# A change to a kernel

A Trainium2 kernel in Tile. Each change is traced through the code before it is run; then its result is given, and at the end why.

## The inputs

The reference program's inputs, by name, type and shape:

~~~text
x: float32 [32, 512, 512]
adj: float32 [32, 512, 512]
L0_gnn_Wq: float32 [512, 512]
L0_gnn_bq: float32 [512]
L0_gnn_Wk: float32 [512, 512]
L0_gnn_bk: float32 [512]
L0_gnn_Wv: float32 [512, 512]
L0_gnn_bv: float32 [512]
L0_gnn_Wo: float32 [512, 512]
L0_gnn_bo: float32 [512]
L0_gnn_gamma: float32 [512]
L0_gnn_beta: float32 [512]
L1_gnn_fc_w: float32 [512, 512]
L1_gnn_fc_b: float32 [512]
L1_gnn_q_w: float32 [1, 512]
L1_gnn_q_b: float32 [1]
L1_gnn_k_w: float32 [1, 512]
L1_gnn_k_b: float32 [1]
~~~

## The kernel

This version passes the check below.

~~~python
from contextlib import ExitStack
import concourse.bass as bass
import concourse.tile as tile
from concourse import mybir
from concourse.bass import ts
from concourse.masks import make_identity
from concourse._compat import with_exitstack
FP = mybir.dt.float32
I32 = mybir.dt.int32
AF = mybir.ActivationFunctionType
ALU = mybir.AluOpType
AX = mybir.AxisListType
PE = mybir.EngineType.PE
P = 128
HEADS = 8
LN_EPS = 1e-5
ADJ_MIN = 1e-8
NEG_INF = -1e9
LEAKY_SLOPE = 0.01
SUM_MIN, SUM_MAX = 1e-17, 1e17
@with_exitstack
def kernel_body(
    ctx: ExitStack,
    tc: tile.TileContext,
    x: bass.AP,
    adj: bass.AP,
    wqT: bass.AP,
    wkT: bass.AP,
    wvT: bass.AP,
    woT: bass.AP,
    fcT: bass.AP,
    bq: bass.AP,
    bk: bass.AP,
    bv: bass.AP,
    bo: bass.AP,
    gamma: bass.AP,
    beta: bass.AP,
    fc_b: bass.AP,
    q_w: bass.AP,
    k_w: bass.AP,
    q_b: bass.AP,
    k_b: bass.AP,
    out: bass.AP,
):
    nc = tc.nc
    B, N, D = x.shape
    DK = D // HEADS
    NC = N // P
    DC = D // P
    NPAIR = HEADS // 2
    SCALE = 1.0 / (DK ** 0.5)
    assert 2 * DK == P and N == 512 and D == 512
    const = ctx.enter_context(tc.tile_pool(name="const", bufs=1))
    nc.scalar.preload_act_table_set("natural_log_exp_and_others")
    ident = const.tile([P, P], FP, name="ident")
    make_identity(nc, ident)
    ones = const.tile([P, P], FP, name="ones")
    nc.gpsimd.memset(ones, 1.0)
    eps = const.tile([P, 1], FP, name="eps")
    nc.gpsimd.memset(eps, LN_EPS)
    seen = const.tile([P, 2 * B + 1], FP, name="seen")
    def load_weight(w, name):
        w_sb = const.tile([P, DC, D], FP, name=name)
        nc.sync.dma_start(out=w_sb, in_=w.rearrange("(c p) o -> p c o", p=P))
        return w_sb
    def load_row(pool, v, name):
        v_sb = pool.tile([P, v.shape[0]], FP, name=name)
        nc.sync.dma_start(out=v_sb, in_=v.partition_broadcast(P))
        return v_sb
    def load_col(pool, v, name):
        v_sb = pool.tile([P, DC], FP, name=name)
        nc.sync.dma_start(out=v_sb, in_=v)
        return v_sb
    def load_b(dst, src):
        nc.sync.dma_start(out=dst, in_=src.rearrange("(c p) d -> p c d", p=P))
    BL = 32
    def load_blocks(dst, src):
        for j in range(P // BL):
            nc.sync.dma_start(
                out=dst[j * BL : (j + 1) * BL, :, :].rearrange("r t (m f) -> r t m f", f=BL),
                in_=src.rearrange("(m r) (t j f) -> j r t m f", r=BL, j=P // BL, f=BL)[j],
            )
    def spread_blocks(dst, src):
        for i in range(P // BL):
            for j in range(P // BL):
                nc.sync.dma_start(
                    out=dst[j * BL : (j + 1) * BL, i, :].rearrange("r (m f) -> r m f", f=BL),
                    in_=src[i * BL : (i + 1) * BL, :, :].rearrange(
                        "r c (t q f) -> q r (c t) f", q=P // BL, f=BL)[j],
                )
    K = {}
    def load_first_constants():
        K["wq"] = load_weight(wqT, "wq")
        K["bq"] = load_col(const, bq, "bq")
        nc.vector.tensor_scalar_mul(K["bq"], K["bq"], SCALE)
        K["wk"] = load_weight(wkT, "wk")
        K["bk"] = load_col(const, bk, "bk")
        K["wv"] = load_weight(wvT, "wv")
    def load_constants():
        K["wo"] = load_weight(woT, "wo")
        K["fc"] = load_weight(fcT, "fc")
        K["bo"] = load_row(const, bo, "bo")
        K["gamma"] = load_row(const, gamma, "gamma")
        K["cc"] = load_row(const, beta, "cc")
        K["q0"] = load_row(const, q_b, "q0")
        K["k0"] = load_row(const, k_b, "k0")
        for name in ("uq", "uk"):
            K[name] = const.tile([P, D], FP, name=name)
    def fold_units(psum, scratch):
        rows, more = scratch
        fcb, qw, kw, junk = (rows[:, i, :] for i in range(4))
        diag = [more[:, 0, :], more[:, 1, :]]
        bvc, gc, bc, part0, part1, col0, col1 = (
            more[:, 2, 4 * i : 4 * i + 4] for i in range(7)
        )
        extra = more[:, 2, 32:34]
        for row, vec in ((fcb, fc_b), (qw, q_w), (kw, k_w)):
            nc.sync.dma_start(out=row, in_=vec.partition_broadcast(P))
        with nc.allow_non_contiguous_dma("three vectors"):
            for col, vec in ((bvc, bv), (gc, gamma), (bc, beta)):
                nc.sync.dma_start(out=col, in_=vec.rearrange("(c p) -> p c", p=P))
        def row_times(col, w, name):
            ps = psum.tile([P, D], FP, tag="m", name=f"ps_{name}")
            for c in range(DC):
                nc.tensor.matmul(
                    ps, col[:, c : c + 1].to_broadcast([P, P]), w[:, c, :],
                    start=(c == 0), stop=(c == DC - 1),
                )
            return ps
        vectors = (
            (qw, col0, part0, diag[0], "uq", K["q0"]),
            (kw, col1, part1, diag[1], "uk", K["k0"]),
        )
        def bias():
            nc.vector.tensor_add(K["bo"], K["bo"], row_times(bvc, K["wo"], "bvwo"))
            for w, col, _, _, _, _ in vectors:
                for c in range(DC):
                    nc.vector.scalar_tensor_tensor(
                        junk, K["fc"][:, c, :], 1.0, w, ALU.mult, ALU.mult,
                        accum_out=col[:, c : c + 1],
                    )
        def offset():
            nc.vector.tensor_add(K["cc"], K["cc"], row_times(bc, K["fc"], "bfc"))
            nc.vector.tensor_add(K["cc"], K["cc"], fcb)
            for w, col, part, dg, _, b0 in vectors:
                nc.vector.tensor_mul(part, col, bc)
                nc.vector.scalar_tensor_tensor(
                    junk, fcb, 1.0, w, ALU.mult, ALU.mult, accum_out=extra[:, 1:2]
                )
                nc.vector.tensor_add(b0, b0, extra[:, 1:2])
                nc.vector.tensor_mul(col, col, gc)
                for c in range(DC):
                    nc.vector.tensor_scalar_mul(dg[:, ts(c, P)], ident, col[:, c : c + 1])
            for c in range(DC):
                nc.vector.tensor_scalar_mul(
                    K["fc"][:, c, :], K["fc"][:, c, :], gc[:, c : c + 1]
                )
        def spread():
            for _, _, part, dg, name, b0 in vectors:
                ps = psum.tile([P, D], FP, tag="m", name=f"ps_{name}")
                nc.tensor.matmul(ps, ones, dg, start=True, stop=True)
                nc.vector.tensor_copy(K[name], ps)
                ps = psum.tile([P, D], FP, tag="m", name=f"ps_{name}_part")
                nc.tensor.matmul(ps[:, :DC], ones, part, start=True, stop=True)
                nc.vector.tensor_reduce(extra[:, 0:1], ps[:, :DC], AX.X, ALU.add)
                nc.vector.tensor_add(b0, b0, extra[:, 0:1])
        return [bias, offset, spread]
    def transpose_units(src, dst, psum, evict, name):
        units = []
        for i in range(4):
            def unit(i=i):
                pt = psum.tile([P, 512], FP, tag="m", name=f"pt_{name}_{i}")
                for c in range(4):
                    nc.tensor.transpose(pt[:, ts(c, P)], src[:, c, ts(i, P)], ident)
                evict(dst[:, i, :], pt)
            units.append(unit)
        return units
    def product(ps, lhs, rhs):
        for i in range(4):
            nc.tensor.matmul(ps, lhs(i), rhs(i), start=(i == 0), stop=(i == 3))
    def v_units(s, psum, name):
        def unit(c):
            pv = psum.tile([P, D], FP, tag="m", name=f"pv_{name}_{c}")
            product(pv, lambda i: s["xT"][:, i, ts(c, P)], lambda i: K["wv"][:, i, :])
            nc.scalar.copy(s["v"][:, c, :], pv)
        return [lambda c=c: unit(c) for c in range(NC)]
    def qk_units(s, p, qT, kT, psum, name):
        def unit(w, b, to, scale, what):
            ps = psum.tile([P, N], FP, tag="m", name=f"p{what}_{name}_{p}")
            product(ps, lambda i: w[:, i, ts(p, P)], lambda i: s["xT"][:, i, :])
            nc.scalar.activation(to, ps, AF.Identity, bias=b[:, p : p + 1], scale=scale)
        return [
            lambda: unit(K["wq"], K["bq"], qT, SCALE, "q"),
            lambda: unit(K["wk"], K["bk"], kT, 1.0, "k"),
        ]
    def wo_units(s, psum, small, name):
        s["mv"] = small.tile([P, NC, 2], FP, tag="mv", name=f"mv_{name}")
        def unit(c):
            n = s["n"][:, c, :]
            pw = psum.tile([P, D], FP, tag="m", name=f"pw_{name}_{c}")
            product(pw, lambda i: s["oT"][i][:, ts(c, P)], lambda i: K["wo"][:, i, :])
            nc.vector.tensor_add(n, pw, n)
            st = small.tile([P, 6], FP, tag="st", name=f"st_{name}_{c}")
            nc.vector.bn_stats(st, n)
            nc.vector.bn_aggr(s["mv"][:, c, :], st)
        return [lambda c=c: unit(c) for c in range(NC)]
    def normalise(s, small, work, name):
        mean, var = s["mv"][:, :, 0], s["mv"][:, :, 1]
        rstd = small.tile([P, NC], FP, tag="rstd", name=f"rstd_{name}")
        t = small.tile([P, NC], FP, tag="rt", name=f"rt_{name}")
        nc.scalar.activation(rstd, var, AF.Ln, bias=eps)
        nc.scalar.activation(rstd, rstd, AF.Exp, scale=-0.5)
        nc.vector.tensor_mul(t, rstd, rstd)
        nc.vector.scalar_tensor_tensor(t, var, LN_EPS, t, ALU.add, ALU.mult)
        nc.vector.tensor_scalar(t, t, -0.5, 1.5, ALU.mult, ALU.add)
        nc.vector.tensor_mul(rstd, rstd, t)
        s["q"] = small.tile([P, NC], FP, tag="q", name=f"q_{name}")
        s["k"] = small.tile([P, NC], FP, tag="k", name=f"k_{name}")
        for c in range(NC):
            n = s["n"][:, c, :]
            nc.vector.tensor_scalar(
                n, n, mean[:, c : c + 1], rstd[:, c : c + 1], ALU.subtract, ALU.mult
            )
            for u, to in ((K["uk"], s["k"]), (K["uq"], s["q"])):
                junk = work.tile([P, D], FP, tag="junk", name=f"junk_{name}_{c}")
                nc.vector.scalar_tensor_tensor(
                    junk, n, 1.0, u, ALU.mult, ALU.mult, accum_out=to[:, c : c + 1]
                )
        nc.vector.tensor_scalar_add(s["k"], s["k"], K["k0"])
        nc.vector.tensor_scalar_add(s["q"], s["q"], K["q0"])
    def spread_k(s, work, dram, name):
        d = dram.tile([NC, P], FP, tag="dk", name=f"dk_{name}")
        with nc.allow_non_contiguous_dma("one column per tile of rows"):
            nc.sync.dma_start(out=d.rearrange("c p -> p c"), in_=s["k"])
        s["kb"] = work.tile([P, NC, P], FP, tag="kb", name=f"kb_{name}")
        nc.sync.dma_start(
            out=s["kb"], in_=d.unsqueeze(0).to_broadcast([P, NC, P])
        )
    def weigh(s, small, name):
        kb = s["kb"].rearrange("p c m -> p (c m)")
        e = s["e"]
        nc.vector.tensor_scalar(e, e, 1.0, -NEG_INF, ALU.subtract, ALU.mult)
        s["r"] = small.tile([P, NC], FP, tag="r", name=f"r_{name}")
        for c in range(NC):
            ec = e[:, c, :]
            nc.vector.scalar_tensor_tensor(ec, kb, s["q"][:, c : c + 1], ec, ALU.add, ALU.add)
            nc.vector.scalar_tensor_tensor(ec, ec, LEAKY_SLOPE, ec, ALU.mult, ALU.max)
            nm = small.tile([P, 1], FP, tag="nm", name=f"nm_{name}_{c}")
            nc.vector.tensor_reduce(nm, ec, AX.X, ALU.max, negate=True)
            nc.scalar.activation(ec, ec, AF.Exp, bias=nm, accum_out=s["r"][:, c : c + 1])
        nc.vector.reciprocal(s["r"], s["r"])
    def residual(s):
        def over(row):
            return row.unsqueeze(1).to_broadcast([P, NC, D])
        nc.vector.tensor_mul(s["yb"], s["n"], over(K["gamma"]))
        nc.vector.tensor_add(s["yb"], s["yb"], over(K["cc"]))
    def z_units(s, psum, name):
        def unit(d):
            pz = psum.tile([P, N], FP, tag="m", name=f"pz_{name}_{d}")
            product(pz, lambda i: s["n"][:, i, ts(d, P)], lambda i: s["eT"][:, i, :])
            nc.scalar.copy(s["zT"][:, d, :], pz)
        return [lambda d=d: unit(d) for d in range(DC)]
    def out_units(s, dst, psum, work, name):
        def unit(c):
            pg = psum.tile([P, D], FP, tag="m", name=f"pg_{name}_{c}")
            product(pg, lambda i: s["zT"][:, i, ts(c, P)], lambda i: K["fc"][:, i, :])
            o = work.tile([P, D], FP, tag="o", name=f"o_{name}_{c}", bufs=2)
            nc.scalar.activation(o, pg, AF.Copy, scale=s["r"][:, c : c + 1])
            nc.vector.tensor_add(o, o, s["yb"][:, c, :])
            nc.sync.dma_start(out=dst[ts(c, P), :], in_=o)
        return [lambda c=c: unit(c) for c in range(NC)]
    def fast(ctx):
        io = ctx.enter_context(tc.tile_pool(name="io", bufs=1))
        act = ctx.enter_context(tc.tile_pool(name="act", bufs=1))
        small = ctx.enter_context(tc.tile_pool(name="small", bufs=4))
        ps_s = ctx.enter_context(tc.tile_pool(name="ps_s", bufs=2, space=bass.MemoryType.PSUM))
        ps_o = ctx.enter_context(tc.tile_pool(name="ps_o", bufs=1, space=bass.MemoryType.PSUM))
        ps_m = ctx.enter_context(tc.tile_pool(name="ps_m", bufs=3, space=bass.MemoryType.PSUM))
        dram = ctx.enter_context(tc.tile_pool(name="dram", bufs=2, space=bass.MemoryType.DRAM))
        S = [dict() for _ in range(B)]
        def load_x(b):
            s = S[b]
            if b == 0:
                s["n"] = act.tile([P, NC, D], FP, tag="n", name=f"n_{b}")
                load_b(s["n"], x[b])
            else:
                s["x"] = io.tile([P, DC, N], FP, tag="x", name=f"x_{b}")
                load_blocks(s["x"], x[b])
        def load_a(b):
            s = S[b]
            s["a"] = io.tile([P, NC, N], FP, tag="a", name=f"a_{b}")
            load_blocks(s["a"], adj[b])
        def load_again(b):
            s = S[b]
            if b == B - 1:
                s["n"] = io.tile([P, NC, D], FP, tag="x", name=f"n_{b}")
            elif b > 0:
                s["n"] = act.tile([P, NC, D], FP, tag="n", name=f"n_{b}")
            if b > 0:
                load_b(s["n"], x[b])
            if b < B - 1:
                s["e"] = act.tile([P, NC, N], FP, tag="L1", name=f"e_{b}", bufs=2)
                load_b(s["e"], adj[b])
            for c in range(NC):
                nc.gpsimd.tensor_add(s["n"][:, c, :], s["n"][:, c, :], K["bo"])
        def load_last_e():
            s = S[B - 1]
            s["e"] = io.tile([P, NC, N], FP, tag="a", name=f"e_{B - 1}")
            load_b(s["e"], adj[B - 1])
        def transposes(dst, src):
            return [
                lambda c=c: nc.vector.transpose(dst[:, c, :], src[:, c, :]) for c in range(4)
            ]
        def xT(b):
            s = S[b]
            s["xT"] = act.tile([P, DC, N], FP, tag="xT", name=f"xT_{b}")
            if b == 0:
                return transpose_units(s["n"], s["xT"], ps_m, nc.scalar.copy, f"x_{b}")
            return transposes(s["xT"], s["x"])
        def cT(b):
            s = S[b]
            s["cT"] = act.tile([P, NC, N], FP, tag="cT", name=f"cT_{b}", bufs=2)
            return transposes(s["cT"], s["a"])
        def v(b):
            s = S[b]
            s["v"] = act.tile([P, NC, D], FP, tag="v", name=f"v_{b}", bufs=2)
            return v_units(s, ps_m, b)
        def qk(b, p):
            s = S[b]
            s["qT", p] = act.tile([P, N], FP, tag="qT", name=f"qT_{b}_{p}", bufs=2)
            s["kT", p] = act.tile([P, N], FP, tag="kT", name=f"kT_{b}_{p}", bufs=2)
            return qk_units(s, p, s["qT", p], s["kT", p], ps_m, b)
        def score(b, p, kc):
            s = S[b]
            sc = ps_s.tile([P, 2, N], FP, tag="s", name=f"sc_{b}_{p}_{kc}")
            for j in range(2):
                rows = slice(j * DK, (j + 1) * DK)
                nc.tensor.matmul(
                    sc[:, j, :], s["kT", p][rows, ts(kc, P)], s["qT", p][rows, :],
                    start=True, stop=True,
                )
            at = act.tile([P, 2, N], FP, tag="at", name=f"at_{b}_{p}_{kc}", bufs=6)
            nc.scalar.activation(at, sc, AF.Exp)
            nc.vector.scalar_tensor_tensor(
                at, s["cT"][:, kc, :].unsqueeze(1).to_broadcast([P, 2, N]), ADJ_MIN, at,
                ALU.max, ALU.mult,
            )
            s["at", p, kc] = at
        def first_sum(b, p):
            s = S[b]
            s["as", p] = act.tile([P, 2, N], FP, tag="as", name=f"as_{b}_{p}", bufs=2)
            nc.vector.tensor_add(s["as", p], s["at", p, 0], s["at", p, 1])
        def last_sums(b, p):
            s = S[b]
            for kc in range(2, NC):
                nc.vector.tensor_add(s["as", p], s["as", p], s["at", p, kc])
        def values(b, p):
            s = S[b]
            s.setdefault("oT", [None] * NPAIR)
            def part(half):
                if half == 0:
                    s["po", p] = ps_o.tile([P, N], FP, tag="po", name=f"po_{b}_{p}")
                for kc in (2 * half, 2 * half + 1):
                    for j in range(2):
                        h = 2 * p + j
                        nc.tensor.matmul(
                            s["po", p][j * DK : (j + 1) * DK, :],
                            s["v"][:, kc, h * DK : (h + 1) * DK],
                            s["at", p, kc][:, j, :],
                            start=(kc == 0), stop=(kc == NC - 1),
                        )
                if half == 1:
                    s["oT"][p] = act.tile([P, N], FP, tag="oT", name=f"oT_{b}_{p}", bufs=6)
                    nc.scalar.copy(s["oT"][p], s["po", p])
            return [lambda: part(0), lambda: part(1)]
        def divide(b, p):
            s = S[b]
            ps = ps_m.tile([P, N], FP, tag="m", name=f"ps_{b}_{p}")
            for h in range(4):
                nc.tensor.matmul(
                    ps[h * BL : (h + 1) * BL, :], ones[:, :BL], s["as", p + h // 2][:, h % 2, :],
                    start=True, stop=True,
                )
            r = act.tile([P, N], FP, tag="r", name=f"r_{b}_{p}", bufs=1)
            nc.scalar.copy(r, ps)
            m = 4 * N // P
            d0 = dram.tile([4, N], FP, tag="d0", name=f"d0_{b}_{p}")
            nc.sync.dma_start(out=d0, in_=r.rearrange("(h r) n -> h r n", r=BL)[:, 0, :])
            c = small.tile([P, 2, m], FP, tag="c", name=f"c_{b}_{p}")
            nc.sync.dma_start(out=c[:, 0, :], in_=d0.rearrange("h (a m) -> (h a) m", m=m))
            i = 2 * b + p // 2
            nc.vector.tensor_scalar(c[:, 1, :], c[:, 0, :], SUM_MAX, None, ALU.is_le)
            nc.vector.scalar_tensor_tensor(
                c[:, 1, :], c[:, 0, :], SUM_MIN, c[:, 1, :], ALU.is_ge, ALU.mult,
                accum_out=seen[:, i : i + 1],
            )
            nc.vector.reciprocal(c[:, 0, :], c[:, 0, :])
            d1 = dram.tile([P, m], FP, tag="d1", name=f"d1_{b}_{p}")
            nc.sync.dma_start(out=d1, in_=c[:, 0, :])
            s["R", p] = act.tile([P, 2, N], FP, tag="R", name=f"R_{b}_{p}")
            d1 = d1.rearrange("(k j a) m -> j k (a m)", k=2, j=2)
            for j in range(2):
                nc.sync.dma_start(
                    out=s["R", p][j * DK : (j + 1) * DK, :, :],
                    in_=d1[j].unsqueeze(0).to_broadcast([DK, 2, N]),
                )
        def scale(b, p):
            s = S[b]
            for k in range(2):
                oT = s["oT"][p + k]
                nc.vector.tensor_mul(oT, oT, s["R", p][:, k, :])
        def divide_here(b, p):
            s = S[b]
            ps = ps_m.tile([P, N], FP, tag="m", name=f"ps_{b}_{p}")
            for j in range(2):
                nc.tensor.matmul(
                    ps[j * DK : (j + 1) * DK, :], ones[:, :DK], s["as", p][:, j, :],
                    start=True, stop=True,
                )
            i = 2 * B - 1 + p % 2
            r = act.tile([P, N], FP, tag="r", name=f"rs_{b}_{p}", bufs=1)
            R = act.tile([P, 2, N], FP, tag="R", name=f"t_{b}_{p}")
            t, junk = R[:, 0, :], R[:, 1, :]
            nc.scalar.activation(r, ps, AF.Ln)
            nc.scalar.activation(r, r, AF.Exp, scale=-1.0)
            nc.vector.tensor_mul(t, ps, r)
            nc.vector.scalar_tensor_tensor(
                junk, ps, SUM_MAX, t, ALU.is_le, ALU.mult, accum_out=seen[:, i : i + 1]
            )
            nc.vector.scalar_tensor_tensor(t, t, 2.0, r, ALU.subtract, ALU.mult)
            oT = s["oT"][p]
            nc.vector.scalar_tensor_tensor(oT, oT, -1.0, t, ALU.mult, ALU.mult)
        def z(b):
            s = S[b]
            s["zT"] = act.tile([P, DC, N], FP, tag="L1", name=f"zT_{b}", bufs=2)
            return z_units(s, ps_m, b)
        def eT(b):
            s = S[b]
            s["eT"] = act.tile([P, NC, N], FP, tag="L1", name=f"eT_{b}", bufs=2)
            if b == B - 1:
                return transpose_units(s["e"], s["eT"], ps_m, nc.scalar.copy, f"e_{b}")
            eP = s["eP"].rearrange("p q (c t f) -> p t c q f", c=NC, f=BL)
            return [lambda t=t: nc.vector.transpose(
                s["eT"][:, t, :].rearrange("p (c q f) -> p c q f", c=NC, f=BL), eP[:, t]
            ) for t in range(NC)]
        def find_range():
            low = const.tile([P, 2], FP, name="low")
            g = seen[:, : 2 * B - 1]
            nc.vector.tensor_scalar(g, g, 4 * N // P - 0.5, None, ALU.is_ge)
            nc.vector.tensor_reduce(low[:, 0:1], g, AX.X, ALU.min)
            t = seen[:, 2 * B - 1 :]
            nc.vector.tensor_scalar_add(t, t, -float(N))
            nc.vector.tensor_mul(t, t, t)
            nc.vector.tensor_scalar(t, t, 0.25, None, ALU.is_le)
            nc.vector.tensor_reduce(low[:, 1:2], t, AX.X, ALU.min)
            pf = ps_m.tile([P, 512], FP, tag="m", name="pf")
            nc.tensor.transpose(pf[:2, :P], low, ident)
            least = const.tile([2, 1], FP, name="least")
            nc.vector.tensor_reduce(least, pf[:2, :P], AX.X, ALU.min)
            one = ps_m.tile([P, 512], FP, tag="m", name="one")
            nc.tensor.transpose(one[:1, :2], least, ident[:2, :2])
            bad = const.tile([1, 1], FP, name="bad")
            nc.vector.tensor_reduce(bad, one[:1, :2], AX.X, ALU.min)
            flag = const.tile([1, 1], I32, name="flag")
            nc.vector.tensor_scalar(flag, bad, -1.0, 1.0, ALU.mult, ALU.add)
            return flag
        def slot(b, p):
            nonlocal rest
            last, nxt = b - 1, b + 1
            def between(long, short):
                n, m, units = len(long), len(short), []
                for i, u in enumerate(long):
                    units.append(u)
                    units += short[i * m // n : (i + 1) * m // n]
                return units
            behind = None
            if p == 0:
                one = []
                if last >= 0:
                    one = values(last, 3) + [lambda: divide(last, 2)]
                    behind = lambda: scale(last, 2)
                two = qk(b, 1)
                three = []
                if b >= 2:
                    two = between(two, eT(b - 2))
                    three = z(b - 2)
            if p == 1:
                one = values(b, 0)
                two = qk(b, 2)
                three = wo_units(S[last], ps_m, small, last) if last >= 0 else [bias]
            if p == 2:
                if last >= 0:
                    normalise(S[last], small, act, last)
                    spread_k(S[last], act, dram, last)
                one = values(b, 1) + [lambda: divide(b, 0)]
                behind = lambda: scale(b, 0)
                two = qk(b, 3)
                three = []
                if b >= 2:
                    three = out_units(S[b - 2], out[b - 2], ps_m, act, b - 2)
                if nxt < B:
                    three = between(three, xT(nxt)) if three else xT(nxt)
                if b == 0:
                    three = [offset] + three
                if b == B - 1 and b >= 2:
                    three, rest = three[:2], three[2:]
            if p == 3:
                one = values(b, 2)
                if b == B - 1:
                    one = one + [lambda: divide_here(b, 2)]
                two = qk(nxt, 0) if nxt < B else []
                if last >= 0:
                    two = two[:1] + [lambda: layer1(last)] + two[1:]
                if b == 0:
                    two = two + [spread]
                if b == B - 1 and b >= 2:
                    two = rest + two
                if nxt < B:
                    two = between(two, cT(nxt))
                three = v(nxt) if nxt < B else []
            for kc in (0, 1):
                score(b, p, kc)
            for u in one:
                u()
            for kc in (2, 3):
                score(b, p, kc)
            for u in two[:1]:
                u()
            first_sum(b, p)
            for u in two[1:]:
                u()
            if behind:
                behind()
            for u in three:
                u()
            last_sums(b, p)
        def layer1(b):
            s = S[b]
            weigh(s, small, b)
            if b < B - 1:
                s["eP"] = io.tile([P, NC, N], FP, tag="a", name=f"eP_{b}")
                spread_blocks(s["eP"], s["e"])
            s["yb"] = act.tile([P, NC, D], FP, tag="yb", name=f"yb_{b}")
            residual(s)
        load_x(0)
        load_first_constants()
        load_a(0)
        load_constants()
        for u in xT(0) + qk(0, 0) + v(0) + cT(0):
            u()
        bias, offset, spread = fold_units(
            ps_m,
            (
                act.tile([P, 4, 512], FP, tag="L1", name="fold_rows", bufs=2),
                act.tile([P, 4, 512], FP, tag="yb", name="fold_more"),
            ),
        )
        rest = []
        for b in range(B):
            for p in range(NPAIR):
                if p == 0 and b + 1 < B:
                    load_x(b + 1)
                if p == 1 and b + 1 < B:
                    load_a(b + 1)
                if p == 1 and b >= 1:
                    load_again(b - 1)
                slot(b, p)
        last = B - 1
        load_again(last)
        for u in values(last, 3) + [lambda: divide_here(last, 3)]:
            u()
        for u in wo_units(S[last], ps_m, small, last):
            u()
        normalise(S[last], small, act, last)
        spread_k(S[last], act, dram, last)
        if last >= 1:
            for u in eT(last - 1) + [load_last_e] + z(last - 1):
                u()
        layer1(last)
        if last >= 1:
            for u in out_units(S[last - 1], out[last - 1], ps_m, act, last - 1):
                u()
        for u in eT(last):
            u()
        flag = find_range()
        for u in z(last) + out_units(S[last], out[last], ps_m, act, last):
            u()
        return flag
    def general(ctx, b):
        act = ctx.enter_context(tc.tile_pool(name="g_act", bufs=1))
        small = ctx.enter_context(tc.tile_pool(name="g_small", bufs=2))
        ps_s = ctx.enter_context(tc.tile_pool(name="g_ps_s", bufs=1, space=bass.MemoryType.PSUM))
        ps_m = ctx.enter_context(tc.tile_pool(name="g_ps_m", bufs=2, space=bass.MemoryType.PSUM))
        dram = ctx.enter_context(tc.tile_pool(name="g_dram", bufs=1, space=bass.MemoryType.DRAM))
        def tile3(name):
            return act.tile([P, 4, 512], FP, name=f"g_{name}")
        def of(t):
            return t[bass.ds(b, 1)].rearrange("o n d -> (o n) d")
        s = {k: tile3(k) for k in ("n", "a", "e", "xT", "v", "yb", "eT", "zT")}
        load_b(s["n"], of(x))
        load_b(s["a"], of(adj))
        load_b(s["e"], of(adj))
        units = transpose_units(s["n"], s["xT"], ps_m, nc.scalar.copy, "gx")
        units += v_units(s, ps_m, "g")
        for u in units:
            u()
        for c in range(NC):
            nc.gpsimd.tensor_add(s["n"][:, c, :], s["n"][:, c, :], K["bo"])
        s["oT"] = []
        for p in range(NPAIR):
            qT = act.tile([P, N], FP, tag="qT", name=f"g_qT_{p}")
            kT = act.tile([P, N], FP, tag="kT", name=f"g_kT_{p}")
            for u in qk_units(s, p, qT, kT, ps_m, "g"):
                u()
            att = act.tile([P, 2, NC, N], FP, tag="att", name=f"g_att_{p}")
            for c in range(NC):
                sc = ps_s.tile([P, 2, N], FP, tag="s", name=f"g_sc_{p}_{c}")
                for j in range(2):
                    rows = slice(j * DK, (j + 1) * DK)
                    nc.tensor.matmul(
                        sc[:, j, :], qT[rows, ts(c, P)], kT[rows, :], start=True, stop=True
                    )
                nmax = small.tile([P, 2], FP, tag="nmax", name=f"g_nmax_{p}_{c}")
                nc.vector.tensor_reduce(nmax, sc, AX.X, ALU.max, negate=True)
                rsum = small.tile([P, 2], FP, tag="rsum", name=f"g_rsum_{p}_{c}")
                for j in range(2):
                    at = att[:, j, c, :]
                    nc.scalar.activation(at, sc[:, j, :], AF.Exp, bias=nmax[:, j : j + 1])
                    nc.vector.scalar_tensor_tensor(
                        at, s["a"][:, c, :], ADJ_MIN, at, ALU.max, ALU.mult,
                        accum_out=rsum[:, j : j + 1],
                    )
                nc.vector.reciprocal(rsum, rsum)
                for j in range(2):
                    at = att[:, j, c, :]
                    nc.vector.tensor_scalar_mul(at, at, rsum[:, j : j + 1])
            po = ps_m.tile([P, N], FP, tag="po", name=f"g_po_{p}", bufs=1)
            for j in range(2):
                for kc in range(NC):
                    pt = ps_m.tile([P, N], FP, tag="m", name=f"g_pa_{p}_{j}_{kc}")
                    for c in range(NC):
                        nc.tensor.transpose(pt[:, ts(c, P)], att[:, j, c, ts(kc, P)], ident)
                    atT = act.tile([P, N], FP, tag="atT", name=f"g_atT_{p}_{j}_{kc}", bufs=2)
                    nc.scalar.copy(atT, pt)
                    h = 2 * p + j
                    nc.tensor.matmul(
                        po[j * DK : (j + 1) * DK, :], s["v"][:, kc, h * DK : (h + 1) * DK], atT,
                        start=(kc == 0), stop=(kc == NC - 1),
                    )
            oT = act.tile([P, N], FP, tag="oT", name=f"g_oT_{p}", bufs=NPAIR)
            nc.vector.tensor_copy(oT, po)
            s["oT"].append(oT)
        for u in wo_units(s, ps_m, small, "g"):
            u()
        normalise(s, small, act, "g")
        spread_k(s, act, dram, "g")
        weigh(s, small, "g")
        residual(s)
        units = transpose_units(s["e"], s["eT"], ps_m, nc.scalar.copy, "ge")
        units += z_units(s, ps_m, "g") + out_units(s, of(out), ps_m, act, "g")
        for u in units:
            u()
    with ExitStack() as inner, tc.manual_schedule(engines={PE}):
        flag = fast(inner)
    again = nc.values_load(flag[0:1, 0:1], min_val=0, max_val=1,
                           skip_runtime_bounds_check_because="it is 0 or 1 by its making")
    with tc.If(again > 0):
        with tc.For_i(0, B, 1) as b, ExitStack() as inner:
            general(inner, b)
def kernel(**inputs):
    import numpy as _np
    import concourse.bacc as _bacc
    import concourse.tile as _tile
    from concourse import mybir as _mybir
    from concourse.bass_utils import run_bass_kernel_spmd as _run
    g = {name: _np.asarray(a) for name, a in inputs.items()}
    d = g["x"].shape[-1]
    laid = {
        "x": g["x"],
        "adj": g["adj"],
        "wqT": g["L0_gnn_Wq"].T,
        "wkT": g["L0_gnn_Wk"].T,
        "wvT": g["L0_gnn_Wv"].T,
        "woT": g["L0_gnn_Wo"].T,
        "fcT": g["L1_gnn_fc_w"].T,
        "bq": g["L0_gnn_bq"].reshape(d // P, P).T,
        "bk": g["L0_gnn_bk"].reshape(d // P, P).T,
        "bv": g["L0_gnn_bv"],
        "bo": g["L0_gnn_bo"],
        "gamma": g["L0_gnn_gamma"],
        "beta": g["L0_gnn_beta"],
        "fc_b": g["L1_gnn_fc_b"],
        "q_w": g["L1_gnn_q_w"].reshape(d),
        "k_w": g["L1_gnn_k_w"].reshape(d),
        "q_b": g["L1_gnn_q_b"],
        "k_b": g["L1_gnn_k_b"],
    }
    nc = _bacc.Bacc("TRN2", target_bir_lowering=False, num_devices=1)
    arrays, args = {}, []
    for name, a in laid.items():
        a = _np.ascontiguousarray(a)
        arrays[f"in_{name}_dram"] = a
        args.append(nc.dram_tensor(f"in_{name}_dram", a.shape, _mybir.dt.from_np(a.dtype), kind="ExternalInput").ap())
    args.append(nc.dram_tensor("out_0_dram", g["x"].shape, FP, kind="ExternalOutput").ap())
    with _tile.TileContext(nc) as tc:
        kernel_body(tc, *args)
    r = _run(nc, [arrays], core_ids=[0])
    return r.results[0]["out_0_dram"]
~~~

## The check

Each version is built for the chip and then run in the instruction-level simulator with its race detector on. The run must end, and the outputs must be finite and agree with the reference within bounds. A version can fail by a data race, a semaphore race, a deadlock, NaN or inf, wrong values, a read of memory that it has not written, or a refusal by the build. The simulator fills memory that was never written with NaN and refuses most reads of bytes that still belong to an earlier tile. Tile gives a tile its slot at its first write; tiles of one tag take their slots in the order in which the code first writes them, while other ready work may be reordered; a deadlock over slots is found when the kernel is built. The race detector takes semaphore waits and drains, with what follows from them, as order. Queue order serves between TensorE's matmuls and transposes, except in the row-tile case below; on another engine it does not order a compute instruction's write after an earlier compute instruction's read, whatever the distance. It also counts as data races, when nothing orders them, two engines on one PSUM bank and 32-partition quadrant, reads included; two matmuls from different row tiles of one tiling mode into one bank and quadrant; and two Pool instructions in which different Q7 cores both read or both write the same 16 partitions, the cores being counted from each operand's start partition. A wait on an engine's compute instruction covers its earlier compute instructions. Most reads of SBUF or PSUM bytes last written under another tensor's name are refused, padding included.

## Change 1, to the kernel above

~~~diff
--- before.py
+++ after.py
@@ -11,6 +11,7 @@
 ALU = mybir.AluOpType
 AX = mybir.AxisListType
 PE = mybir.EngineType.PE
+DVE = mybir.EngineType.DVE
 P = 128
 HEADS = 8
 LN_EPS = 1e-5
@@ -49,7 +50,7 @@
     DC = D // P
     NPAIR = HEADS // 2
     SCALE = 1.0 / (DK ** 0.5)
-    assert 2 * DK == P and N == 512 and D == 512
+    assert 2 * DK == P and N == 512 and D == 512 and B >= 2
     const = ctx.enter_context(tc.tile_pool(name="const", bufs=1))
     nc.scalar.preload_act_table_set("natural_log_exp_and_others")
     ident = const.tile([P, P], FP, name="ident")
@@ -214,13 +215,16 @@
         nc.vector.scalar_tensor_tensor(t, var, LN_EPS, t, ALU.add, ALU.mult)
         nc.vector.tensor_scalar(t, t, -0.5, 1.5, ALU.mult, ALU.add)
         nc.vector.tensor_mul(rstd, rstd, t)
-        s["q"] = small.tile([P, NC], FP, tag="q", name=f"q_{name}")
-        s["k"] = small.tile([P, NC], FP, tag="k", name=f"k_{name}")
         for c in range(NC):
             n = s["n"][:, c, :]
             nc.vector.tensor_scalar(
                 n, n, mean[:, c : c + 1], rstd[:, c : c + 1], ALU.subtract, ALU.mult
             )
+    def dots(s, small, work, name):
+        s["q"] = small.tile([P, NC], FP, tag="q", name=f"q_{name}")
+        s["k"] = small.tile([P, NC], FP, tag="k", name=f"k_{name}")
+        for c in range(NC):
+            n = s["n"][:, c, :]
             for u, to in ((K["uk"], s["k"]), (K["uq"], s["q"])):
                 junk = work.tile([P, D], FP, tag="junk", name=f"junk_{name}_{c}")
                 nc.vector.scalar_tensor_tensor(
@@ -236,10 +240,12 @@
         nc.sync.dma_start(
             out=s["kb"], in_=d.unsqueeze(0).to_broadcast([P, NC, P])
         )
+    def mask(s):
+        e = s["e"]
+        nc.vector.tensor_scalar(e, e, 1.0, -NEG_INF, ALU.subtract, ALU.mult)
     def weigh(s, small, name):
         kb = s["kb"].rearrange("p c m -> p (c m)")
         e = s["e"]
-        nc.vector.tensor_scalar(e, e, 1.0, -NEG_INF, ALU.subtract, ALU.mult)
         s["r"] = small.tile([P, NC], FP, tag="r", name=f"r_{name}")
         for c in range(NC):
             ec = e[:, c, :]
@@ -248,6 +254,7 @@
             nm = small.tile([P, 1], FP, tag="nm", name=f"nm_{name}_{c}")
             nc.vector.tensor_reduce(nm, ec, AX.X, ALU.max, negate=True)
             nc.scalar.activation(ec, ec, AF.Exp, bias=nm, accum_out=s["r"][:, c : c + 1])
+    def invert(s):
         nc.vector.reciprocal(s["r"], s["r"])
     def residual(s):
         def over(row):
@@ -341,19 +348,22 @@
                 )
             at = act.tile([P, 2, N], FP, tag="at", name=f"at_{b}_{p}_{kc}", bufs=6)
             nc.scalar.activation(at, sc, AF.Exp)
-            nc.vector.scalar_tensor_tensor(
-                at, s["cT"][:, kc, :].unsqueeze(1).to_broadcast([P, 2, N]), ADJ_MIN, at,
-                ALU.max, ALU.mult,
-            )
             s["at", p, kc] = at
-        def first_sum(b, p):
-            s = S[b]
-            s["as", p] = act.tile([P, 2, N], FP, tag="as", name=f"as_{b}_{p}", bufs=2)
-            nc.vector.tensor_add(s["as", p], s["at", p, 0], s["at", p, 1])
-        def last_sums(b, p):
-            s = S[b]
-            for kc in range(2, NC):
-                nc.vector.tensor_add(s["as", p], s["as", p], s["at", p, kc])
+        def factors(b, p, half):
+            s = S[b]
+            kcs = (2 * half, 2 * half + 1)
+            for kc in kcs:
+                at = s["at", p, kc]
+                nc.vector.scalar_tensor_tensor(
+                    at, s["cT"][:, kc, :].unsqueeze(1).to_broadcast([P, 2, N]), ADJ_MIN, at,
+                    ALU.max, ALU.mult,
+                )
+            if half == 0:
+                s["as", p] = act.tile([P, 2, N], FP, tag="as", name=f"as_{b}_{p}", bufs=2)
+                nc.vector.tensor_add(s["as", p], s["at", p, 0], s["at", p, 1])
+            else:
+                for kc in kcs:
+                    nc.vector.tensor_add(s["as", p], s["as", p], s["at", p, kc])
         def values(b, p):
             s = S[b]
             s.setdefault("oT", [None] * NPAIR)
@@ -388,6 +398,11 @@
             nc.sync.dma_start(out=d0, in_=r.rearrange("(h r) n -> h r n", r=BL)[:, 0, :])
             c = small.tile([P, 2, m], FP, tag="c", name=f"c_{b}_{p}")
             nc.sync.dma_start(out=c[:, 0, :], in_=d0.rearrange("h (a m) -> (h a) m", m=m))
+            s["c", p] = c
+        def divided(b, p):
+            s = S[b]
+            c = s["c", p]
+            m = 4 * N // P
             i = 2 * b + p // 2
             nc.vector.tensor_scalar(c[:, 1, :], c[:, 0, :], SUM_MAX, None, ALU.is_le)
             nc.vector.scalar_tensor_tensor(
@@ -464,77 +479,7 @@
             flag = const.tile([1, 1], I32, name="flag")
             nc.vector.tensor_scalar(flag, bad, -1.0, 1.0, ALU.mult, ALU.add)
             return flag
-        def slot(b, p):
-            nonlocal rest
-            last, nxt = b - 1, b + 1
-            def between(long, short):
-                n, m, units = len(long), len(short), []
-                for i, u in enumerate(long):
-                    units.append(u)
-                    units += short[i * m // n : (i + 1) * m // n]
-                return units
-            behind = None
-            if p == 0:
-                one = []
-                if last >= 0:
-                    one = values(last, 3) + [lambda: divide(last, 2)]
-                    behind = lambda: scale(last, 2)
-                two = qk(b, 1)
-                three = []
-                if b >= 2:
-                    two = between(two, eT(b - 2))
-                    three = z(b - 2)
-            if p == 1:
-                one = values(b, 0)
-                two = qk(b, 2)
-                three = wo_units(S[last], ps_m, small, last) if last >= 0 else [bias]
-            if p == 2:
-                if last >= 0:
-                    normalise(S[last], small, act, last)
-                    spread_k(S[last], act, dram, last)
-                one = values(b, 1) + [lambda: divide(b, 0)]
-                behind = lambda: scale(b, 0)
-                two = qk(b, 3)
-                three = []
-                if b >= 2:
-                    three = out_units(S[b - 2], out[b - 2], ps_m, act, b - 2)
-                if nxt < B:
-                    three = between(three, xT(nxt)) if three else xT(nxt)
-                if b == 0:
-                    three = [offset] + three
-                if b == B - 1 and b >= 2:
-                    three, rest = three[:2], three[2:]
-            if p == 3:
-                one = values(b, 2)
-                if b == B - 1:
-                    one = one + [lambda: divide_here(b, 2)]
-                two = qk(nxt, 0) if nxt < B else []
-                if last >= 0:
-                    two = two[:1] + [lambda: layer1(last)] + two[1:]
-                if b == 0:
-                    two = two + [spread]
-                if b == B - 1 and b >= 2:
-                    two = rest + two
-                if nxt < B:
-                    two = between(two, cT(nxt))
-                three = v(nxt) if nxt < B else []
-            for kc in (0, 1):
-                score(b, p, kc)
-            for u in one:
-                u()
-            for kc in (2, 3):
-                score(b, p, kc)
-            for u in two[:1]:
-                u()
-            first_sum(b, p)
-            for u in two[1:]:
-                u()
-            if behind:
-                behind()
-            for u in three:
-                u()
-            last_sums(b, p)
-        def layer1(b):
+        def softmax(b):
             s = S[b]
             weigh(s, small, b)
             if b < B - 1:
@@ -542,12 +487,79 @@
                 spread_blocks(s["eP"], s["e"])
             s["yb"] = act.tile([P, NC, D], FP, tag="yb", name=f"yb_{b}")
             residual(s)
+            invert(s)
+        def run(units):
+            for u in units:
+                u()
+        def slot(b, p):
+            nonlocal rest
+            last, nxt = b - 1, b + 1
+            for kc in (0, 1):
+                score(b, p, kc)
+            if p == 0 and last >= 0:
+                run(values(last, 3))
+                divide(last, 2)
+            if p > 0:
+                run(values(b, p - 1))
+            if p == 2:
+                divide(b, 0)
+            factors(b, p, 0)
+            if p == 2 and last >= 0:
+                normalise(S[last], small, act, last)
+            if p == 3:
+                scale(b, 0)
+                if b == B - 1:
+                    divide_here(b, 2)
+            for kc in (2, 3):
+                score(b, p, kc)
+            factors(b, p, 1)
+            if p < 3:
+                run(qk(b, p + 1))
+            elif nxt < B:
+                run(qk(nxt, 0))
+            if p == 0:
+                if last >= 0:
+                    divided(last, 2)
+                if b >= 2:
+                    run(eT(b - 2))
+                if nxt < B:
+                    load_a(nxt)
+                if b >= 2:
+                    run(z(b - 2))
+                if last >= 0:
+                    scale(last, 2)
+            if p == 1:
+                if nxt < B:
+                    run(cT(nxt))
+                if last >= 0:
+                    mask(S[last])
+                run(wo_units(S[last], ps_m, small, last) if last >= 0 else [bias])
+            if p == 2:
+                divided(b, 0)
+                if last >= 0:
+                    dots(S[last], small, act, last)
+                    spread_k(S[last], act, dram, last)
+                if nxt < B:
+                    run(xT(nxt))
+                units = [offset] if b == 0 else []
+                if b >= 2:
+                    units = out_units(S[b - 2], out[b - 2], ps_m, act, b - 2)
+                if b == B - 1:
+                    units, rest = units[:2], units[2:]
+                run(units)
+            if p == 3:
+                run(rest)
+                if last >= 0:
+                    softmax(last)
+                if b == 0:
+                    spread()
+                if nxt < B:
+                    run(v(nxt))
         load_x(0)
         load_first_constants()
         load_a(0)
         load_constants()
-        for u in xT(0) + qk(0, 0) + v(0) + cT(0):
-            u()
+        run(xT(0) + qk(0, 0) + v(0) + cT(0))
         bias, offset, spread = fold_units(
             ps_m,
             (
@@ -560,31 +572,26 @@
             for p in range(NPAIR):
                 if p == 0 and b + 1 < B:
                     load_x(b + 1)
-                if p == 1 and b + 1 < B:
-                    load_a(b + 1)
                 if p == 1 and b >= 1:
                     load_again(b - 1)
                 slot(b, p)
         last = B - 1
         load_again(last)
-        for u in values(last, 3) + [lambda: divide_here(last, 3)]:
-            u()
-        for u in wo_units(S[last], ps_m, small, last):
-            u()
+        run(values(last, 3))
+        divide_here(last, 3)
+        run(wo_units(S[last], ps_m, small, last))
         normalise(S[last], small, act, last)
+        dots(S[last], small, act, last)
         spread_k(S[last], act, dram, last)
-        if last >= 1:
-            for u in eT(last - 1) + [load_last_e] + z(last - 1):
-                u()
-        layer1(last)
-        if last >= 1:
-            for u in out_units(S[last - 1], out[last - 1], ps_m, act, last - 1):
-                u()
-        for u in eT(last):
-            u()
+        run(eT(last - 1))
+        load_last_e()
+        run(z(last - 1))
+        mask(S[last])
+        softmax(last)
+        run(out_units(S[last - 1], out[last - 1], ps_m, act, last - 1))
+        run(eT(last))
         flag = find_range()
-        for u in z(last) + out_units(S[last], out[last], ps_m, act, last):
-            u()
+        run(z(last) + out_units(S[last], out[last], ps_m, act, last))
         return flag
     def general(ctx, b):
         act = ctx.enter_context(tc.tile_pool(name="g_act", bufs=1))
@@ -653,14 +660,17 @@
         for u in wo_units(s, ps_m, small, "g"):
             u()
         normalise(s, small, act, "g")
+        dots(s, small, act, "g")
         spread_k(s, act, dram, "g")
+        mask(s)
         weigh(s, small, "g")
+        invert(s)
         residual(s)
         units = transpose_units(s["e"], s["eT"], ps_m, nc.scalar.copy, "ge")
         units += z_units(s, ps_m, "g") + out_units(s, of(out), ps_m, act, "g")
         for u in units:
             u()
-    with ExitStack() as inner, tc.manual_schedule(engines={PE}):
+    with ExitStack() as inner, tc.manual_schedule(engines={PE, DVE}):
         flag = fast(inner)
     again = nc.values_load(flag[0:1, 0:1], min_val=0, max_val=1,
                            skip_runtime_bounds_check_because="it is 0 or 1 by its making")
~~~

### Trace

1. The hunks, in diff order.
   - `DVE` constant is added, and the assert gains `B >= 2`.
   - `normalise` loses its dot products to `dots` (small tags `q`, `k`; act tag `junk`).
   - `weigh` loses the scaling of `e` to `mask` and the reciprocal of `r` to `invert`.
   - `score` loses its multiply; `factors(b, p, half)` takes it, with both sums (tags `at` with 6 slots, `as` with 2, `cT` with 2).
   - `divide` ends after the load of `c`; `divided` does the range test, reciprocal, `d1` and `R`.
   - `layer1` becomes `softmax`, with `invert` last. `slot` is rewritten in one fixed order. `load_a(nxt)` moves into slot p=0.
   - The tail is rewritten in the same style; `general` calls the split helpers.
   - `manual_schedule(engines={PE})` becomes `{PE, DVE}`.

2. Meaning of the last hunk. In the passing kernel only TensorE is held to written order, and VectorE work that is ready may overtake. Now VectorE instructions inside `fast` keep written order too. So for each pool tag, a VectorE first write of a new tile must not come before a VectorE access of the tile whose slot it needs. The tags follow one by one.

3. Tag `at`, 6 slots. Slot (b,1): four tiles of p=0 are held, and scores 0 and 1 take the other two. `run(values(b, p - 1))` comes before scores 2 and 3, so the p=0 tiles are read and released. The p=0 `factors` calls lie in the previous slot. The same holds at (b,0) through `values(last, 3)`. No cycle here.

4. Tag `as`, 2 slots. At (b,2) `as_0` and `as_1` are held; `divide(b, 0)` reads both on TensorE before `factors(b, 2, 0)` writes `as_2`. At (b,0) `divide(last, 2)` likewise precedes `factors(b, 0, 0)`. At (B-1,3) `as_3` takes the slot of `as_1`, and `divide_here(b, 2)` reads `as_2`, which was completed at (B-1,2). This closes.

5. Tags `R`, `c` and `r` of `divide`. `s["c", p] = c` is set in `divide(b, 0)` and read in `divided(b, 0)` of the same slot. `R` is filled there and read by `scale(b, 0)` at p=3, ahead of `divide_here(b, 2)`, whose first VectorE write of its own `R` comes later. `scale(last, 2)` at (b,0) follows `divided(last, 2)`, and `wo_units` reads `oT` at (b,1). The scaled tiles are written before they are read.

6. Tags `xT` and `x`. `xT(nxt)` at (b,2) overwrites `xT_b`, whose last reader is `qk(b,3)`, run earlier in that slot. `v(nxt)` and `qk(nxt,0)` follow at p=3. `load_x(b+1)` comes at p=0, after `xT(b)` at (b-1,2). Closed.

7. Tag `a`, one slot: `a_0`, `a_1` at (0,0) after `cT(0)`, `a_2` at (1,0) after `cT(1)` at (0,1), `eP_0` at (1,3) after `cT(2)` at (1,1), `a_3` at (2,0) just after `eT(0)` has read `eP_0`. At the tail `eT(last - 1)` precedes `load_last_e()`. Could the moved `load_a` stall VectorE? `cT(nxt)` waits at p=1 for a load whose release stands earlier, so no.

8. Tag `L1`, two slots: `fold_rows`, `e_0` (1,1), `eT_0` and `zT_0` (2,0), `e_1` (2,1). `eT_0` takes the slot of `fold_rows`, whose readers end in `offset` at (0,2); `zT_0` takes that of `e_0`, read by `spread_blocks` at (1,3); `e_1` takes that of `eT_0`, read by `z(0)`. At the tail `zT_last` needs `zT_{last-1}`, read by `out_units(last - 1)`, which stands before `z(last)`. Closed.

9. Tag `n` in `act`: `n_0`, then `n_1` at (2,1), after `z(0)` at (2,0) and `residual(0)` at (1,3). `dots` at p=2 runs after `normalise` in the same slot. `mask(S[last])` at p=1 follows `load_again(b - 1)`, which precedes `slot`. `e` is masked once before `weigh`, in `general` too.

10. Tag `yb`, declared `act.tile([P, NC, D], FP, tag="yb", name=f"yb_{b}")` in a pool with `bufs=1` and no override: one slot. Order of first writes: `fold_more`, `yb_0` at (1,3), `yb_1` at (2,3), up to `yb_{B-2}` at (B-1,3), and `yb_{B-1}` in the tail. `fold_more` is last used in `spread` at (0,3), before (1,3). For a middle b, `out_units(b-2)` at (b,2) reads `yb_{b-2}` before `softmax(b-1)` at (b,3). For b = B-1 the remainder is in `rest`, and `run(rest)` stands before `softmax(last)`. The slot loop closes.

11. The tail for the same tag. With last = B-1 the printed order is `mask(S[last])`, `softmax(last)`, `run(out_units(S[last - 1], ...))`. Inside `softmax(last)` the call `residual(s)` begins with `nc.vector.tensor_mul(s["yb"], s["n"], over(K["gamma"]))`: the first write of `yb_{B-1}`, on VectorE. The slot is held by `yb_{B-2}`, written at (B-1,3). Its readers are the four `nc.vector.tensor_add(o, o, s["yb"][:, c, :])` in `out_units(last - 1)`, also on VectorE, and they are written after `softmax(last)`.

12. Does anything free that slot sooner? No `out_units(B-2)` call occurs in the slot loop: at b = B-1 it handles only `S[b - 2]`, and `rest` comes from the same list. For B = 2, `rest` is empty and `yb_0` is read only by this tail call. A second slot is not given, and `yb` sits in `act`, not in `small`. So the `tensor_mul` waits for the release of `yb_{B-2}`, the release waits for adds behind it on the same in-order engine, and those cannot be issued. The wait closes on itself for every B that the new assert admits.

13. Why this order served before: the old tail also had `layer1(last)` ahead of `out_units(last - 1)`, but VectorE was outside the manual schedule. The adds and their TensorE products were ready and could overtake the residual. The TensorE products stand after z(last-1) and before eT(last), and need nothing from `residual`. Adding `DVE` to the set removes the overtaking.

14. Operands. The split helpers issue the same instructions on the same engines as before. `factors` combines two SBUF tensors starting at partition 0. `divide_here` keeps its PSUM operand single per instruction. `invert` runs before any `out_units` of its batch, so `r` is inverted before ScalarE uses it as scale. No new illegal operand or unwritten read appears.

15. Weighing. Every other rotation closes. The one-slot `yb` tag in the tail forms a cycle inside VectorE's own written order, certain on every schedule, and a cycle over slots is found when the kernel is built, before any value or race can be examined. The forecast is a deadlock reported in the build, at the first write of `yb_{B-1}`.

Verdict before the run: it deadlocks (chance of passing: 4 in 100).

### Result

The version deadlocked.

~~~text
DeadlockException: Deadlock detected!
Tile yb_31_15722 (needed by I-15723, InstTensorTensor from kernel.py::262) is waiting for a slot of tag 'yb' of pool 'act' (bufs=1); all of that tag's slots are held by yb_30_15563.
Tile o_30_2_15749 (needed by I-15750, InstActivation from kernel.py::275) is waiting for a slot of tag 'o' of pool 'act' (bufs=2); all of that tag's slots are held by o_30_0_15731, o_30_1_15740.
If the tiles on a line above must be live at the same time, raise bufs= for their tag or give some of them another tag.
  line 715, in kernel: with _tile.TileContext(nc) as tc:
~~~

## Trying a fix

Steps 11 and 12 found it: `yb_31` waits for the `bufs=1` slot held by `yb_30`, whose adds stand behind it in VectorE's order. With those adds unissued, `o_30_0` and `o_30_1` keep both slots from `o_30_2`. The repair must put `out_units(S[last - 1], ...)` before `softmax(last)`.

~~~diff
--- before.py
+++ after.py
@@ -588,6 +588,6 @@
         run(z(last - 1))
         mask(S[last])
+        run(out_units(S[last - 1], out[last - 1], ps_m, act, last - 1))
         softmax(last)
-        run(out_units(S[last - 1], out[last - 1], ps_m, act, last - 1))
         run(eT(last))
         flag = find_range()
~~~

The four adds now precede the first write of `yb_31`, so `yb_30` and the `o` tiles are released. Their `zT_30` and inverted `r_30` come from earlier calls, and TensorE's order stays the same because `softmax` issues no matmul. `eT_31` and `zT_31` still find their `L1` slots freed by `z(30)` and `out_units(30)`. What remains is a value or race fault that the build stop hid; the helpers keep their operands, so that seems unlikely. Chance of passing: 91 in 100.

The patched version passed the check.

The run confirms that the printed order closed the wait and that no second fault stood behind it under this check; the patched version was not run on a chip. The patch cures the fault and keeps the whole change. `weigh(31)` now stands behind the four adds on VectorE too, though only `residual(31)` needs to. So the try's "must" was too strong: what has to follow the adds in the tail is the first write of `yb_31` in `residual`, and `weigh` and `invert` could stay ahead of them. That variant was not run.

## Why change 1 failed

The rule that decides the case is that a tile gets its slot at its first write, as the check's text says, and that an engine in `manual_schedule` keeps its written order, as the code's engine set asks. Before the change the set held only `PE`, so ready VectorE adds could go ahead of the residual's first write, although the tail was printed in the same order.

On a chip. The build stops while the instructions are being ordered, so no program exists and nothing reaches a chip.

The trace in hindsight. Steps 11 and 12 decided it and hold: the pair and the single slot they name are those of the message, and step 13 names what protected the old order. The secondary wait of tag `o` was not foreseen; it follows from the same blocked adds. The patched version keeps the rotations that steps 3 to 9 closed, and it passed, so their doubts are settled for this check.

To carry over. When a change adds an engine to the manual schedule, check each tag against its number of slots, the tail after the loop included. Before that engine's first write of a tile that needs an old tile's slot, the code must have written that engine's accesses of the old tile, and also whatever work of that engine the old tile's accesses on other engines wait for. A tag with one slot leaves the least room.
